# A change to a kernel

A Trainium2 kernel in raw Bass. Each change is traced through the code before it is run; then its result is given, and at the end why.

## The inputs

From the reference program:

~~~python
kernel_name = 'mk_conv_seq_d2_conv_nchw512_3912d8'
~~~

The reference program's inputs, by name, type and shape:

~~~text
x: float32 [8, 512, 32, 32]
L0_conv_Wq: float32 [512, 512]
L0_conv_bq: float32 [512]
L0_conv_Wk: float32 [512, 512]
L0_conv_bk: float32 [512]
L0_conv_Wv: float32 [512, 512]
L0_conv_bv: float32 [512]
L0_conv_Wo: float32 [512, 512]
L0_conv_bo: float32 [512]
L0_conv_Wsp: float32 [8, 512]
L0_conv_bsp: float32 [8]
L0_conv_Wse1: float32 [32, 512]
L0_conv_bse1: float32 [32]
L0_conv_Wse2: float32 [512, 32]
L0_conv_bse2: float32 [512]
L0_conv_gamma: float32 [512]
L0_conv_beta: float32 [512]
L1_conv_PE: float32 [32, 32, 32]
L1_conv_Wq: float32 [256, 512]
L1_conv_bq: float32 [256]
L1_conv_Wk: float32 [256, 512]
L1_conv_bk: float32 [256]
L1_conv_Wv: float32 [512, 512]
L1_conv_bv: float32 [512]
L1_conv_W1: float32 [512, 512]
L1_conv_b1: float32 [512]
L1_conv_W2: float32 [512, 512]
L1_conv_b2: float32 [512]
~~~

## The kernel

This version passes the check below. Parts that the changes do not touch are left out, as marked.

~~~python
from contextlib import ExitStack
import concourse.bass as bass
from concourse import mybir
F32 = mybir.dt.float32
F32R = mybir.dt.float32r
ALU = mybir.AluOpType
ACT = mybir.ActivationFunctionType
AX_X = mybir.AxisListType.X
P = 128
B, C, H, W = 8, 512, 32, 32
N = H * W
HALF = 512
NH = N // HALF
CC = C // P
HEADS = 8
PAIRS = HEADS // 2
D = C // HEADS
NT = N // P
TILES = 2 * NT
GT = TILES // NH
SE = C // 16
G = 7
# ... lines 23 to 25 left out
DQ = 32
QS1 = 2 * DQ
SCALE0 = D ** -0.5
SCALE1 = 1.0 / float(DQ) ** 0.5
FIRST = 0
MISH_TOP = 20.0
V0 = {name: i * CC for i, name in enumerate(["bq", "bk", "bv", "bo", "bse2", "gamma", "beta"])}
# ... lines 33 to 35 left out
def spread(n):
    cell = [i * G // n for i in range(n)]
    return [(cell.index(g), n - cell[::-1].index(g)) for g in range(G)]
def layer0(nc, x, w_qkv, w_out, vec, w_sp, b_sp, w_se1, b_se1, w_se2, ident_d, mask_d, y):
    with ExitStack() as ctx:
        def sb(name, shape, dt=F32):
            return ctx.enter_context(nc.sbuf_tensor(name, shape, dt))
        def ps(name, shape):
            return ctx.enter_context(nc.psum_tensor(name, shape, F32))
        def sem(name):
            return ctx.enter_context(nc.semaphore(name))
        ident = sb("ident0", [P, P])
# ... lines 48 to 61 stand in the diff
        yt = sb("yt", [P, CC, N])
        rstd = sb("rstd", [P, N])
        gate = sb("gate", [HEADS, N])
        rows = sb("rows", [HEADS, G, W])
        cells = sb("cells", [HEADS, G, G])
        wide = sb("wide", [HEADS, G, W])
        mrow = sb("mrow", [HEADS, 3, N])
        pooled = sb("pooled", [P, CC])
# ... lines 70 to 78 stand in the diff
        k2 = [sb(f"k2_{j}", [D + 4, N], F32R) for j in range(2)]
        vt = sb("vt0", [P, NT, P])
        prob = sb("prob", [P, 2, N])
        pt = sb("pt", [P, 2, NT, HALF])
        nmax = sb("nmax0", [P, TILES])
        zsum = sb("zsum0", [P, TILES])
        zinv = sb("zinv0", [P, TILES])
        zrow = sb("zrow", [P, HALF])
# ... lines 87 to 97 stand in the diff
        y_out = sem("y_out")
        sp_ps = sem("sp_ps")
        sp_e = sem("sp_e")
        mask_ok = sem("mask_ok")
        pool_ok = sem("pool_ok")
# ... lines 103 to 112 stand in the diff
        exp_ok = sem("exp_ok")
        t_ps = sem("t_ps")
        pt_a, pt_d = sem("pt_a"), sem("pt_d")
        zinv_ok = sem("zinv_ok")
        o_ps = sem("o_ps")
        zrow_ok = sem("zrow_ok")
# ... lines 119 to 125 left out
        dchain = sem("dchain0")
        COPIES = 6 * 16
        def vec_at(name, c):
# ... lines 129 to 134 stand in the diff
                for dst, src in ((ident, ident_d), (wo, w_out), (vecs, vec), (wsp, w_sp), (bsp[:, 0:1], b_sp),
# ... lines 136 to 142 stand in the diff
                    sp.dma_start(mask_d[:, 0:3, :], mrow[:]).then_inc(mask_out, 16)
                    sp.dma_start(mask_d[:, 3:4, :], mrow[:, 2:3, :]).then_inc(mask_out, 16)
# ... lines 145 to 204 stand in the diff
                    for g in range(NH):
# ... lines 206 to 228 stand in the diff
                            pe.matmul(halves(ps_s[j], g), q1[j][:, t * P:(t + 1) * P], halves(k1[j], g),
                                      start=True, stop=False)
                            mm = pe.matmul(halves(ps_s[j], g), q2[j][:, t * P:(t + 1) * P], halves(k2[j], g),
                                           start=False, stop=True)
                        mm.then_inc(s_ps, 1)
                    def turn(i):
                        pe.wait_ge(exp_ok, it * TILES + i + 1)
                        for h, copied in ((0, pt_a), (1, pt_d)):
                            if i:
                                pe.wait_ge(copied, it * TILES + i)
                            for m in range(4 * h, 4 * h + 4):
                                mm = pe.transpose(ps_t[:, m * P:(m + 1) * P], prob[:, i % 2, m * P:(m + 1) * P],
# ... lines 241 to 304 stand in the diff
                                      lambda c: attn[:, c, :], wo_ps)
# ... lines 306 to 325 stand in the diff
                    act.activation(sez[:], sez[:], ACT.Exp, scale=-1.0).then_inc(see_ok, 1)
                def gated(k):
                    act.wait_ge(cw_ok, k + 1)
# ... lines 329 to 346 stand in the diff
                            act.wait_ge(t_ps, (it * TILES + i) * 2 - 2)
                        act.activation(prob[:, i % 2, :], ps_s[i % 2][:], ACT.Exp, bias=nmax[:, i:i + 1],
                                       accum_out=zsum[:, i:i + 1]).then_inc(exp_ok, 1)
                    def copy_t(i):
                        act.wait_ge(t_ps, (it * TILES + i) * 2 + 1)
                        q = i // 2 % 4
                        act.activation(pt[:, i % 2, 0:4, q * P:(q + 1) * P],
                                       ps_t[:, 0:HALF].rearrange("p (m n) -> p m n", m=4),
                                       ACT.Identity).then_inc(pt_a, 1)
                    def copy_z(g):
# ... lines 357 to 396 stand in the diff
                        act.wait_ge(nrm_ok, b * CC + c + 1)
                        act.activation(yt[:, c, :], yt[:, c, :], ACT.Identity, bias=vec_at("beta", c),
                                       scale=vec_at("gamma", c)).then_inc(res_ok, 1)
                    for c in range(CC):
                        act.wait_ge(res_ok, b * CC + c + 1)
                        act.dma_start(y[bass.ds(b, 1), :, c, :].rearrange("o p n -> (o p) n"),
                                      yt[:, c, :]).then_inc(y_out, 16)
            @block.vector
            def _(dve):
                ch = [0]
                STEPS = 8
                def link(ins, k):
# ... lines 409 to 426 stand in the diff
                    for i, (lo, hi) in enumerate(bins(H)):
                        last = dve.tensor_reduce(rows[:, i, :], pixels[:, :, lo:hi], AX_X, ALU.add)
                    link(last, k)
                    for first in (0, 1):
                        n = bins(H)[first][1] - bins(H)[first][0]
                        last = dve.tensor_scalar(rows[:, first::2, :], rows[:, first::2, :], 1.0 / n, None, ALU.mult)
                    link(last, k)
                    for i, (lo, hi) in enumerate(bins(W)):
                        last = dve.tensor_reduce(cells[:, :, i:i + 1], rows[:, :, lo:hi], AX_X, ALU.add)
                    link(last, k)
                    for first in (0, 1):
                        n = bins(W)[first][1] - bins(W)[first][0]
                        last = dve.tensor_scalar(cells[:, :, first::2], cells[:, :, first::2], 1.0 / n, 0.5,
                                                 ALU.mult, ALU.is_gt)
                    link(last, k)
                    for lo, hi, i in ((*s, i) for i, s in enumerate(spread(W))):
                        last = dve.tensor_copy(wide[:, :, lo:hi], cells[:, :, i:i + 1].broadcast_to([HEADS, G, hi - lo]))
                    link(last, k)
                    for r, (scale, bias) in enumerate(((-NEG_HI, NEG_HI), (-NEG_LO, NEG_LO), (1.0, 0.0))):
                        grid = mrow[:, r, :].rearrange("p (h w) -> p h w", h=H)
                        for i, (lo, hi) in enumerate(spread(H)):
                            last = dve.tensor_scalar(grid[:, lo:hi, :],
# ... lines 449 to 469 stand in the diff
                                          negate=True).then_inc(max_ok, 1)
                    def copy_t(i):
                        q = i // 2 % 4
                        dve.wait_ge(t_ps, (it * TILES + i) * 2 + 2)
                        dve.tensor_copy(pt[:, i % 2, 4:8, q * P:(q + 1) * P],
# ... lines 475 to 518 stand in the diff
                        dve.wait_ge(wo_ps, b * CC + c + 1)
                        if c == 0:
                            dve.wait_ge(y_out, b * CC * 16 + 1)
                        dve.scalar_tensor_tensor(yt[:, c, :], ps_s[c % 2][:], vec_at("bo", c), xf[:, c, :],
                                                 ALU.add, ALU.add).then_inc(y_ok, 1)
# ... lines 524 to 537 stand in the diff
            return ctx.enter_context(nc.sbuf_tensor(name, shape, dt))
        def ps(name, shape):
            return ctx.enter_context(nc.psum_tensor(name, shape, F32))
        def sem(name):
            return ctx.enter_context(nc.semaphore(name))
        w1 = sb("w1", [P, CC, C])
        w2 = sb("w2", [P, CC, C])
        vecs = sb("vecs1", [P, len(V1) * CC])
        bv = sb("bv1", [P, C])
        pos = sb("pos", [P, N])
        wpair = [sb(f"wpair1_{u}", [P, CC, 2 * P]) for u in range(2)]
        xin = sb("xin", [P, CC, N])
        full = sb("full1", [P, N])
        high = sb("high1", [P, N], F32R)
        low = sb("low1", [P, N], F32R)
        ks = [[sb(f"ks{u}_{j}", [P, N], F32R) for j in range(2)] for u in range(2)]
        qs = [[sb(f"qs{u}_{j}", [P, N], F32R) for j in range(2)] for u in range(2)]
        vt = [sb(f"vt1_{u}", [P, NT, P]) for u in range(2)]
        vs = sb("vs", [P, 2, 2, D])
        prob = sb("prob1", [P, 2, 2, N])
        attn = sb("attn1", [P, CC, N])
        hid = sb("hid1", [P, CC, N])
# ... lines 560 to 565 left out
        nmax = sb("nmax1", [P, TILES])
        nms = sb("nms", [P, TILES])
        zsum = sb("zsum1", [P, TILES])
        zinv = sb("zinv1", [P, TILES])
        ps_s = [ps(f"ps1_s{i}", [P, N]) for i in range(2)]
        ps_o = ps("ps1_o", [P, N])
        ps_p = ps("ps1_p", [P, N])
        const_in = sem("const1_in")
        x_in = sem("x1_in")
        r_in = sem("r1_in")
        w_in = [sem("w1_in0"), sem("w1_in1")]
        op_in = sem("op_in")
        out_done = sem("out_done")
        qk_ps = sem("qk1_ps")
        v_ps = sem("v1_ps")
        full_ok, high_ok, low_ok = sem("full1_ok"), sem("high1_ok"), sem("low1_ok")
        v_ok = sem("v1_ok")
        s_ps = sem("s1_ps")
        max_ok = sem("max1_ok")
        nms_ok = sem("nms_ok")
        exp_ok = sem("exp1_ok")
        zinv_ok = sem("zinv1_ok")
# ... lines 588 to 600 left out
        def halves(t, g):
            return t[:, g * HALF:(g + 1) * HALF]
        with nc.Block() as block:
            @block.sync
            def _(sp):
                for dst, src in ((w1, w1_d), (w2, w2_d), (vecs, vec), (pos, pe_d)):
                    sp.dma_start(dst[:], src).then_inc(const_in, 16)
                sp.dma_start(bv[:], bv_d.partition_broadcast(P)).then_inc(const_in, 16)
                for u in range(2):
                    sp.dma_start(wpair[u][:], w_qkv[u]).then_inc(w_in[u], 16)
                sp.dma_start(xin[:], y[0]).then_inc(x_in, 16)
                def operands(k, u):
                    sp.wait_ge(low_ok, k + 1)
                    for j in range(2):
                        q = slice(DQ * j, DQ * j + DQ)
                        kk = slice(QS1 + DQ * j, QS1 + DQ * j + DQ)
                        for quad, (q_part, k_part) in enumerate(((high, high), (high, low), (low, high), (low, low))):
                            own = slice(quad * DQ, quad * DQ + DQ)
                            sp.dma_start(qs[u][j][own, :].bitcast(F32), q_part[q, :].bitcast(F32)).then_inc(op_in, 16)
                            sp.dma_start(ks[u][j][own, :].bitcast(F32), k_part[kk, :].bitcast(F32)).then_inc(op_in, 16)
                def weights(k, u):
                    sp.wait_ge(v_ps, k + 1)
                    sp.dma_start(wpair[u % 2][:], w_qkv[(u + 2) % PAIRS]).then_inc(w_in[u % 2], 16)
                operands(0, 0)
                weights(0, 0)
                sp.sem_inc(out_done, 1)
                with sp.Fori(0, B) as b:
                    nxt = sp.snap((b + 1) % B)
                    for u in range(PAIRS):
                        k = sp.snap(b * PAIRS + u + 1)
                        operands(k, (u + 1) % 2)
                        if u == 0:
                            sp.wait_ge(out_done, b * CC * 16 + 1)
                            sp.dma_start(res[:], y[bass.ds(b, 1)].rearrange("o p c n -> (o p) c n")).then_inc(r_in, 16)
                        weights(k, (u + 1) % PAIRS)
                        if u == PAIRS - 2:
                            sp.dma_start(xin[:], y[bass.ds(nxt, 1)].rearrange("o p c n -> (o p) c n")).then_inc(x_in, 16)
                    for c in range(CC):
                        sp.wait_ge(res_ok, b * CC + c + 2)
                        sp.dma_start(out[bass.ds(b, 1), c * P:(c + 1) * P, :].rearrange("o p n -> (o p) n"),
                                     res[:, c, :]).then_inc(out_done, 16)
                sp.wait_ge(out_done, B * CC * 16 + 1)
                sp.wait_ge(x_in, (B + 1) * 16)
                for u in range(2):
                    sp.wait_ge(w_in[u], (B * PAIRS // 2 + 1 + (u == 0)) * 16)
                sp.wait_ge(op_in, (B * PAIRS + 1) * MOVES)
            @block.tensor
            def _(pe):
                def chunk_product(dst, w, src, done):
                    for g in range(NH):
                        for c in range(CC):
                            mm = pe.matmul(halves(dst, g), w(c), halves(src(c), g), start=c == 0, stop=c == CC - 1)
                    mm.then_inc(done, 1)
                def qk_quarter(k, u, n):
# ... lines 655 to 658 left out
                    if n == 3:
                        mm.then_inc(qk_ps, 1)
                def v_tiles(k, u, tiles):
# ... lines 662 to 665 left out
                    if m == NT - 1:
                        mm.then_inc(v_ps, 1)
                def scores(it, u, t):
                    for j in range(2):
                        pe.wait_ge(exp_ok, it * TILES + 2 * t + j + 1)
                        for g in range(NH):
                            mm = pe.matmul(halves(ps_s[j], g), ks[u % 2][j][:, t * P:(t + 1) * P],
                                           halves(qs[u % 2][j], g), start=True, stop=True)
                        mm.then_inc(s_ps, 1)
# ... lines 675 to 743 left out
                def exps(it, t):
                    for j in range(2):
                        i = 2 * t + j
                        act.wait_ge(nms_ok, it * TILES + i + 1)
                        act.wait_ge(o_ps, it * NT + t + 1)
                        act.activation(prob[:, t % 2, j, :], ps_s[j][:], ACT.Exp, bias=nms[:, i:i + 1],
                                       scale=SCALE1, accum_out=zsum[:, i:i + 1]).then_inc(exp_ok, 1)
# ... lines 751 to 790 left out
                def pair_values(k, u):
                    dve.wait_ge(v_ps, k + 1)
                    dve.tensor_tensor(vt[u % 2][:], ps_p[:].rearrange("p (m n) -> p m n", m=NT),
                                      bv[:, u * P:(u + 1) * P].rearrange("p (o n) -> p o n", o=1)
                                      .broadcast_to([P, NT, P]), ALU.add).then_inc(v_ok, 1)
                def maxima(it, t):
                    for j in range(2):
                        i = 2 * t + j
                        dve.wait_ge(s_ps, it * TILES + i + 1)
                        dve.tensor_reduce(nmax[:, i:i + 1], ps_s[j][:], AX_X, ALU.max,
                                          negate=True).then_inc(max_ok, 1)
                        dve.wait_ge(max_ok, it * TILES + i + 1)
                        dve.tensor_scalar(nms[:, i:i + 1], nmax[:, i:i + 1], SCALE1, None,
                                          ALU.mult).then_inc(nms_ok, 1)
# ... lines 805 to 902 left out
~~~

## The check

Each version is built for the chip and then run in the instruction-level simulator with its race detector on. The run must end, and the outputs must be finite and agree with the reference within bounds. A version can fail by a data race, a semaphore race, a deadlock, NaN or inf, wrong values, a read of memory that it has not written, or a refusal by the build. The simulator fills memory that was never written with NaN and refuses most reads of bytes that still belong to an earlier tile.

## Change 1, to the kernel above

~~~diff
--- before.py
+++ after.py
@@ -48,14 +48,15 @@
         mean_w = sb("mean_w", [P, P])
         wo = sb("wo", [P, CC, C])
         vecs = sb("vecs0", [P, len(V0) * CC])
-        bq8 = sb("bq8", [P, CC])
+        bias = sb("bias", [P, 2])
         eps = sb("eps", [P, 1])
         wsp = sb("wsp", [P, CC, HEADS])
         bsp = sb("bsp", [HEADS, 2])
         wse1 = sb("wse1", [P, CC, SE])
         bse1 = sb("bse1", [SE, 1])
         wse2 = sb("wse2", [SE, C])
-        wpair = sb("wpair0", [P, CC, 3 * P])
+        wqk = sb("wqk", [P, CC, 2 * P])
+        wv = sb("wv", [P, CC, P])
         xraw = sb("xraw", [P, CC, N])
         xf = sb("xf", [P, CC, N])
         attn = sb("attn0", [P, CC, N])
@@ -70,9 +71,9 @@
         hid = sb("hid", [SE, 1])
         sez = sb("sez", [P, CC])
         cw = sb("cw", [P, CC])
-        full = sb("full", [P, N])
-        high = sb("high", [P, N], F32R)
-        low = sb("low", [P, N], F32R)
+        full = sb("full", [P, HALF])
+        high = [sb(f"qk_high{o}", [P, N], F32R) for o in range(2)]
+        low = [sb(f"qk_low{o}", [P, N], F32R) for o in range(2)]
         q1 = [sb(f"q1_{j}", [P, N], F32R) for j in range(2)]
         k1 = [sb(f"k1_{j}", [P, N], F32R) for j in range(2)]
         q2 = [sb(f"q2_{j}", [D + 4, N], F32R) for j in range(2)]
@@ -87,11 +88,11 @@
         ps_s = [ps(f"ps_s{i}", [P, N]) for i in range(2)]
         ps_t = ps("ps_t", [P, N])
         ps_o = ps("ps_o", [P, HALF])
-        ps_z = ps("ps_z", [P, HALF])
+        ps_p = ps("ps_p", [P, HALF])
         const_in = sem("const_in")
         const_ok = sem("const_ok")
         x_in = sem("x_in")
-        w_in = sem("w_in")
+        wqk_in, wv_in = sem("wqk_in"), sem("wv_in")
         mask_out = sem("mask_out")
         mask_in = sem("mask_in")
         q_in, k_in = sem("q_in"), sem("k_in")
@@ -103,10 +104,12 @@
         se1_ps, hid_ok, se2_ps, sez_ok, see_ok = (sem(n) for n in ("se1_ps", "hid_ok", "se2_ps", "sez_ok", "see_ok"))
         cw_ok = sem("cw_ok")
         xf_ok = sem("xf_ok")
-        q_ps, k_ps, v_ps = sem("q_ps"), sem("k_ps"), sem("v_ps")
+        qk_ps = sem("qk_ps")
         full_ok = sem("full_ok")
         high_ok = sem("high_ok")
         low_ok = sem("low_ok")
+        bias_ok = sem("bias_ok")
+        v_ps = sem("v_ps")
         v_ok = sem("v_ok")
         s_ps = sem("s_ps")
         max_ok = sem("max_ok")
@@ -129,6 +132,14 @@
             return vecs[:, V0[name] + c:V0[name] + c + 1]
         def halves(t, g):
             return t[:, g * HALF:(g + 1) * HALF]
+        V_AT = (0, 1)
+        QK_AT = {i: [] for i in range(TILES)}
+        for n in range(4 * CC):
+            QK_AT[2 + n // 2 if n < 4 else n].append((n // CC, n % CC))
+        SP_AT = {i: QK_AT[i] for i in range(GT)}
+        POOL_AT = {2 * c + 2: c for c in range(CC)}
+        SQUEEZE_AT, EXCITE_AT, GATE_AT = 10, 12, 13
+        ENDS = {i: n for i in range(TILES) for n, c in QK_AT[i] if c == CC - 1}
         with nc.Block() as block:
             @block.sync
             def _(sp):
@@ -136,7 +147,12 @@
                                  (wse1, w_se1), (bse1, b_se1), (wse2, w_se2)):
                     sp.dma_start(dst[:] if dst is not bsp else dst, src).then_inc(const_in, 16)
                 sp.dma_start(xraw[:], x[0]).then_inc(x_in, 16)
-                sp.dma_start(wpair[:], w_qkv[0]).then_inc(w_in, 16)
+                def load_qk(pair):
+                    sp.dma_start(wqk[:], w_qkv[pair, :, :, 0:2 * P].rearrange("o p c n -> (o p) c n")).then_inc(wqk_in, 16)
+                def load_v(pair):
+                    sp.dma_start(wv[:], w_qkv[pair, :, :, 2 * P:].rearrange("o p c n -> (o p) c n")).then_inc(wv_in, 16)
+                load_qk(slice(0, 1))
+                load_v(slice(0, 1))
                 sp.wait_ge(const_ok, 1)
                 def gates(k, nxt):
                     sp.wait_ge(mask_ok, k + 1)
@@ -145,60 +161,68 @@
                     sp.wait_ge(xf_ok, k + 1)
                     sp.dma_start(xraw[:], x[nxt].rearrange("o p c n -> (o p) c n")).then_inc(x_in, 16)
                     sp.wait_ge(mask_out, (k + 1) * 32)
-                def project(k, p, nxt):
-                    sp.wait_ge(low_ok, k * 2 + 1)
+                def operands(k, p, nxt):
+                    if k is not FIRST:
+                        sp.wait_ge(s_ps, k * TILES)
+                    sp.wait_ge(low_ok, k * 4 + 2)
                     for j in range(2):
                         own = slice(D * j, D * j + D)
-                        sp.dma_start(q1[j][0:D, :].bitcast(F32), high[own, :].bitcast(F32)).then_inc(q_in, 16)
-                        sp.dma_start(q1[j][D:P, :].bitcast(F32), low[own, :].bitcast(F32)).then_inc(q_in, 16)
-                        sp.dma_start(q2[j][0:D, :].bitcast(F32), high[own, :].bitcast(F32)).then_inc(q_in, 16)
+                        sp.dma_start(q1[j][0:D, :].bitcast(F32), high[0][own, :].bitcast(F32)).then_inc(q_in, 16)
+                        sp.dma_start(q1[j][D:P, :].bitcast(F32), low[0][own, :].bitcast(F32)).then_inc(q_in, 16)
+                        sp.dma_start(q2[j][0:D, :].bitcast(F32), high[0][own, :].bitcast(F32)).then_inc(q_in, 16)
                     for j in range(2):
                         one = mask_d[bass.ds(p * 2 + j, 1)].rearrange("o r n -> (o r) n")
                         sp.dma_start(q2[j][D:D + 2, :].bitcast(F32), one[0:2, :]).then_inc(mask_in, 16)
                         sp.dma_start(k2[j][D:D + 2, :].bitcast(F32), one[2:4, :]).then_inc(mask_in, 16)
                         sp.dma_start(k2[j][D + 2:D + 4, :].bitcast(F32), one[0:2, :]).then_inc(mask_in, 16)
-                    sp.wait_ge(low_ok, k * 2 + 2)
+                    sp.wait_ge(low_ok, k * 4 + 4)
                     for j in range(2):
                         own = slice(D * j, D * j + D)
-                        sp.dma_start(k1[j][0:D, :].bitcast(F32), high[own, :].bitcast(F32)).then_inc(k_in, 16)
-                        sp.dma_start(k1[j][D:P, :].bitcast(F32), high[own, :].bitcast(F32)).then_inc(k_in, 16)
-                        sp.dma_start(k2[j][0:D, :].bitcast(F32), low[own, :].bitcast(F32)).then_inc(k_in, 16)
-                    sp.wait_ge(v_ps, k + 1)
-                    sp.dma_start(wpair[:], w_qkv[nxt].rearrange("o p c n -> (o p) c n")).then_inc(w_in, 16)
+                        sp.dma_start(k1[j][0:D, :].bitcast(F32), high[1][own, :].bitcast(F32)).then_inc(k_in, 16)
+                        sp.dma_start(k1[j][D:P, :].bitcast(F32), high[1][own, :].bitcast(F32)).then_inc(k_in, 16)
+                        sp.dma_start(k2[j][0:D, :].bitcast(F32), low[1][own, :].bitcast(F32)).then_inc(k_in, 16)
+                    load_qk(nxt)
+                    sp.wait_ge(v_ps, k * 2 + 2)
+                    load_v(nxt)
                 gates(0, slice(1, 2))
-                project(0, 0, slice(1, 2))
+                operands(0, 0, slice(1, 2))
                 with sp.Fori(0, B) as b:
                     ahead = sp.snap((b + 2) % B)
                     with sp.Fori(0, PAIRS - 1) as p:
                         nxt = sp.snap((p + 2) % PAIRS)
-                        project(sp.snap(b * PAIRS + p + 1), p + 1, bass.ds(nxt, 1))
+                        operands(sp.snap(b * PAIRS + p + 1), p + 1, bass.ds(nxt, 1))
                     gates(sp.snap(b + 1), bass.ds(ahead, 1))
-                    project(sp.snap(b * PAIRS + PAIRS), 0, slice(1, 2))
+                    operands(sp.snap(b * PAIRS + PAIRS), 0, slice(1, 2))
                 sp.wait_ge(y_out, B * CC * 16 + 1)
                 sp.wait_ge(x_in, (B + 2) * 16)
-                sp.wait_ge(w_in, (B * PAIRS + 2) * 16)
+                sp.wait_ge(wqk_in, (B * PAIRS + 2) * 16)
+                sp.wait_ge(wv_in, (B * PAIRS + 2) * 16)
                 sp.wait_ge(mask_in, (B * PAIRS + 1) * COPIES)
                 sp.wait_ge(q_in, (B * PAIRS + 1) * COPIES)
                 sp.wait_ge(k_in, (B * PAIRS + 1) * COPIES)
             @block.tensor
             def _(pe):
-                def spatial(k):
-                    pe.wait_ge(x_in, (k + 1) * 16)
-                    for g in range(NH):
-                        for c in range(CC):
-                            mm = pe.matmul(halves(ps_s[0][0:HEADS], g), wsp[:, c, :], halves(xraw[:, c, :], g),
-                                           start=c == 0, stop=c == CC - 1)
-                    mm.then_inc(sp_ps, 1)
+                def spatial(k, g, c):
+                    if c == 0:
+                        if g:
+                            pe.wait_ge(sp_e, k * 2 + 1)
+                        elif k is not FIRST:
+                            pe.wait_ge(v_ok, (k * PAIRS) * 2)
+                        pe.wait_ge(x_in, (k + 1) * 16)
+                    mm = pe.matmul(ps_p[0:HEADS, :], wsp[:, c, :], halves(xraw[:, c, :], g),
+                                   start=c == 0, stop=c == CC - 1)
+                    if c == CC - 1:
+                        mm.then_inc(sp_ps, 1)
                 def squeeze(k):
-                    pe.wait_ge(pool_ok, k + 1)
-                    for c in range(CC):
-                        mm = pe.matmul(ps_s[1][0:SE, 0:1], wse1[:, c, :], pooled[:, c:c + 1],
+                    pe.wait_ge(pool_ok, (k + 1) * CC)
+                    for c in range(CC):
+                        mm = pe.matmul(ps_p[0:SE, 0:1], wse1[:, c, :], pooled[:, c:c + 1],
                                        start=c == 0, stop=c == CC - 1)
                     mm.then_inc(se1_ps, 1)
                 def excite(k):
                     pe.wait_ge(hid_ok, k + 1)
                     for c in range(CC):
-                        mm = pe.matmul(ps_s[1][:, HALF + c:HALF + c + 1], wse2[:, c * P:(c + 1) * P], hid[:],
+                        mm = pe.matmul(ps_p[:, 1 + c:2 + c], wse2[:, c * P:(c + 1) * P], hid[:],
                                        start=True, stop=True)
                     mm.then_inc(se2_ps, 1)
                 def chunk_product(dst, w, src, done):
@@ -206,23 +230,31 @@
                         for c in range(CC):
                             mm = pe.matmul(halves(dst, g), w(c), halves(src(c), g), start=c == 0, stop=c == CC - 1)
                     mm.then_inc(done, 1)
-                def queries(k):
-                    pe.wait_ge(w_in, (k + 1) * 16)
-                    chunk_product(ps_s[0], lambda c: wpair[:, c, 0:P], lambda c: xf[:, c, :], q_ps)
-                def keys(k):
-                    chunk_product(ps_s[1], lambda c: wpair[:, c, P:2 * P], lambda c: xf[:, c, :], k_ps)
-                def pair_values(k):
-                    pe.wait_ge(full_ok, k * 2 + 1)
-                    for m in range(NT):
+                def quarter(k, n, c, dst):
+                    if n == 0 and c == 0:
+                        pe.wait_ge(wqk_in, (k + 1) * 16)
+                    mm = pe.matmul(dst, wqk[:, c, n // NH * P:(n // NH + 1) * P], halves(xf[:, c, :], n % NH),
+                                   start=c == 0, stop=c == CC - 1)
+                    if c == CC - 1:
+                        mm.then_inc(qk_ps, 1)
+                def queries_keys(k):
+                    for n in range(4):
                         for c in range(CC):
-                            mm = pe.matmul(ps_s[0][:, m * P:(m + 1) * P], xf[:, c, m * P:(m + 1) * P],
-                                           wpair[:, c, 2 * P:3 * P], start=c == 0, stop=c == CC - 1)
-                    mm.then_inc(v_ps, 1)
-                def attend(it, first, rest):
+                            quarter(k, n, c, halves(ps_s[n // NH], n % NH))
+                def attend(it, last):
+                    def values(g):
+                        if g:
+                            pe.wait_ge(v_ok, it * 2 + 1)
+                        else:
+                            pe.wait_ge(wv_in, (it + 1) * 16)
+                            pe.wait_ge(zrow_ok, it * NH + 1)
+                        for m in range(4):
+                            for c in range(CC):
+                                mm = pe.matmul(ps_p[:, m * P:(m + 1) * P], xf[:, c, (4 * g + m) * P:(4 * g + m + 1) * P],
+                                               wv[:, c, :], start=c == 0, stop=c == CC - 1)
+                        mm.then_inc(v_ps, 1)
                     def scores(i):
                         j, t = i % 2, i // 2
-                        if i == 0:
-                            pe.wait_ge(v_ok, it + 1)
                         if i >= 2:
                             pe.wait_ge(exp_ok, it * TILES + i - 1)
                         for g in range(NH):
@@ -241,64 +273,84 @@
                                                   ident[:])
                             mm.then_inc(t_ps, 1)
                     def weigh(g):
-                        last = GT * g + GT - 1
-                        pe.wait_ge(pt_a, it * TILES + last + 1)
-                        pe.wait_ge(pt_d, it * TILES + last + 1)
+                        end = GT * g + GT - 1
+                        pe.wait_ge(pt_a, it * TILES + end + 1)
+                        pe.wait_ge(pt_d, it * TILES + end + 1)
                         if g:
                             pe.wait_ge(at_ok, it * NH + g)
+                        else:
+                            pe.wait_ge(v_ok, it * 2 + 2)
                         for m in range(NT):
                             for j in range(2):
                                 own = slice(D * j, D * j + D)
                                 pe.matmul(ps_o[own, :], vt[:, m, own], pt[:, j, m, :],
                                           start=m == 0, stop=m == NT - 1)
-                        pe.wait_ge(zinv_ok, it * TILES + last + 1)
+                        pe.wait_ge(zinv_ok, it * TILES + end + 1)
+                        if last:
+                            pe.wait_ge(*((sez_ok, b + 2) if g else (sp_e, b * 2 + 4)))
+                        else:
+                            pe.wait_ge(full_ok, (it + 1) * 4 + 2 * g + 2)
                         for t in range(GT // 2):
                             for j in range(2):
                                 i = GT * g + 2 * t + j
-                                mm = pe.matmul(ps_z[D * j:D * j + D, t * P:(t + 1) * P],
+                                mm = pe.matmul(ps_p[D * j:D * j + D, t * P:(t + 1) * P],
                                                zinv[:, i:i + 1].broadcast_to([P, D]), ident[:],
                                                start=True, stop=True)
                         mm.then_inc(o_ps, 1)
+                    def filler(i):
+                        if i in V_AT:
+                            values(V_AT.index(i))
+                        elif last:
+                            if i in SP_AT:
+                                for n, c in SP_AT[i]:
+                                    spatial(b + 1, n, c)
+                            if i == SQUEEZE_AT:
+                                pe.wait_ge(zrow_ok, it * NH + 2)
+                                squeeze(b + 1)
+                            if i == EXCITE_AT:
+                                excite(b + 1)
+                        else:
+                            for n, c in QK_AT[i]:
+                                if c == 0 and n == 0:
+                                    pe.wait_ge(v_ok, it * 2 + 2)
+                                elif c == 0 and n == 2:
+                                    pe.wait_ge(zrow_ok, it * NH + 2)
+                                elif c == 0:
+                                    pe.wait_ge(full_ok, (it + 1) * 4 + n)
+                                quarter(it + 1, n, c, ps_p[:])
                     pe.wait_ge(q_in, (it + 1) * COPIES)
+                    pe.wait_ge(mask_in, (it + 1) * COPIES)
                     pe.wait_ge(k_in, (it + 1) * COPIES)
-                    pe.wait_ge(mask_in, (it + 1) * COPIES)
                     scores(0)
-                    scores(1)
-                    for i in range(TILES - 1):
-                        if i >= 1 and i != GT:
+                    for i in range(TILES):
+                        if i < TILES - 1 and i != GT:
                             scores(i + 1)
+                        if i != GT:
+                            filler(i)
                         turn(i)
+                        if i == GT:
+                            filler(i)
                         if i == GT - 1:
                             scores(i + 2)
                             weigh(0)
-                    pe.wait_ge(exp_ok, it * TILES + TILES - 1)
-                    first()
-                    turn(TILES - 1)
-                    rest()
                     weigh(1)
                 pe.wait_ge(const_in, 8 * 16)
                 pe.wait_ge(const_ok, 1)
-                spatial(0)
+                for g in range(NH):
+                    for c in range(CC):
+                        spatial(FIRST, g, c)
+                pe.wait_ge(sp_e, 2)
                 squeeze(0)
                 excite(0)
                 pe.wait_ge(xf_ok, 1)
-                pe.wait_ge(sp_e, 1)
-                queries(0)
-                keys(0)
-                pair_values(0)
+                queries_keys(0)
                 with pe.Fori(0, B) as b:
                     with pe.Fori(0, PAIRS - 1) as p:
-                        it = pe.snap(b * PAIRS + p)
-                        attend(it, lambda: queries(it + 1), lambda: keys(it + 1))
-                        pair_values(it + 1)
+                        attend(pe.snap(b * PAIRS + p), False)
                     it = pe.snap(b * PAIRS + PAIRS - 1)
-                    attend(it, lambda: spatial(b + 1), lambda: squeeze(b + 1))
-                    excite(b + 1)
-                    pe.wait_ge(sp_e, b + 2)
+                    attend(it, True)
                     pe.wait_ge(at_ok, (b + 1) * NH * PAIRS)
                     for o in range(CC):
-                        if o == 1:
-                            pe.wait_ge(sez_ok, b + 2)
                         if o >= 2:
                             pe.wait_ge(y_ok, b * CC + o - 1)
                         chunk_product(ps_s[o % 2], lambda c: wo[:, c, o * P:(o + 1) * P],
@@ -306,20 +358,18 @@
                     pe.wait_ge(y_ok, (b + 1) * CC)
                     chunk_product(ps_t, lambda c: mean_w[:], lambda c: yt[:, c, :], mean_ps)
                     pe.wait_ge(xf_ok, b + 2)
-                    queries(it + 1)
-                    keys(it + 1)
+                    queries_keys(it + 1)
                     pe.wait_ge(sq_ok, (b + 1) * CC)
                     chunk_product(ps_t, lambda c: mean_w[:], lambda c: attn[:, c, :], var_ps)
-                    pair_values(it + 1)
             @block.scalar
             def _(act):
-                def spatial(k):
-                    act.wait_ge(sp_ps, k + 1)
-                    act.activation(gate[:], ps_s[0][0:HEADS, :], ACT.Exp, bias=bsp[:, 1:2],
+                def spatial(k, g):
+                    act.wait_ge(sp_ps, k * 2 + g + 1)
+                    act.activation(halves(gate, g), ps_p[0:HEADS, :], ACT.Exp, bias=bsp[:, 1:2],
                                    scale=-1.0).then_inc(sp_e, 1)
                 def squeeze(k):
                     act.wait_ge(se1_ps, k + 1)
-                    act.activation(hid[:], ps_s[1][0:SE, 0:1], ACT.Relu, bias=bse1[:],
+                    act.activation(hid[:], ps_p[0:SE, 0:1], ACT.Relu, bias=bse1[:],
                                    scale=1.0 / N).then_inc(hid_ok, 1)
                 def excite(k):
                     act.wait_ge(sez_ok, k + 1)
@@ -329,18 +379,28 @@
                     for c in range(CC):
                         last = act.activation(xf[:, c, :], xraw[:, c, :], ACT.Identity, scale=cw[:, c:c + 1])
                     last.then_inc(xf_ok, 1)
-                def queries(k, p):
-                    act.wait_ge(q_ps, k + 1)
-                    if k is not FIRST:
-                        act.wait_ge(low_ok, k * 2)
-                    act.activation(full[:], ps_s[0][:], ACT.Identity, bias=bq8[:, bass.ds(p, 1)],
-                                   scale=SCALE0).then_inc(full_ok, 1)
-                def keys(k, p):
-                    act.wait_ge(k_ps, k + 1)
-                    act.wait_ge(low_ok, k * 2 + 1)
-                    act.activation(full[:], ps_s[1][:], ACT.Identity,
-                                   bias=vecs[:, bass.ds(p + V0["bk"], 1)]).then_inc(full_ok, 1)
-                def attend(it, steps):
+                def biases(p):
+                    act.activation(bias[:, 0:1], vecs[:, bass.ds(p + V0["bq"], 1)], ACT.Identity, scale=SCALE0)
+                    act.activation(bias[:, 1:2], vecs[:, bass.ds(p + V0["bk"], 1)], ACT.Identity).then_inc(bias_ok, 1)
+                def quarter(k, n, src):
+                    if n == 0:
+                        act.wait_ge(bias_ok, k + 1)
+                    act.wait_ge(qk_ps, k * 4 + n + 1)
+                    if n or k is not FIRST:
+                        act.wait_ge(low_ok, k * 4 + n)
+                    if n < NH:
+                        ins = act.activation(full[:], src, ACT.Identity, bias=bias[:, 0:1], scale=SCALE0)
+                    else:
+                        ins = act.activation(full[:], src, ACT.Identity, bias=bias[:, 1:2])
+                    ins.then_inc(full_ok, 1)
+                def queries_keys(k):
+                    for n in range(4):
+                        quarter(k, n, halves(ps_s[n // NH], n % NH))
+                def attend(it, p, last):
+                    def values(g):
+                        act.wait_ge(v_ps, it * 2 + g + 1)
+                        act.activation(vt[:, 4 * g:4 * g + 4, :], ps_p[:].rearrange("p (m n) -> p m n", m=4),
+                                       ACT.Identity).then_inc(v_ok, 1)
                     def exps(i):
                         act.wait_ge(max_ok, it * TILES + i + 1)
                         if i >= 2:
@@ -357,40 +417,48 @@
                         act.wait_ge(o_ps, it * NH + g + 1)
                         if g:
                             act.wait_ge(mul_ok, it * NH + g)
-                        act.activation(zrow[:], ps_z[:], ACT.Identity).then_inc(zrow_ok, 1)
+                        act.activation(zrow[:], ps_p[:], ACT.Identity).then_inc(zrow_ok, 1)
                     exps(0)
-                    for i in range(TILES - 1):
-                        exps(i + 1)
-                        copy_t(i)
+                    biases(0 if last else p + 1)
+                    for i in range(TILES):
+                        if i < TILES - 1:
+                            exps(i + 1)
                         if i == GT:
                             copy_z(0)
-                    steps[0]()
-                    copy_t(TILES - 1)
-                    steps[1]()
+                        if i in V_AT:
+                            values(V_AT.index(i))
+                        elif not last and i in ENDS:
+                            quarter(it + 1, ENDS[i], ps_p[:])
+                        elif last and i in SP_AT and i in ENDS:
+                            spatial(b + 1, ENDS[i])
+                        elif last and i == SQUEEZE_AT:
+                            squeeze(b + 1)
+                        elif last and i == GATE_AT:
+                            excite(b + 1)
+                        copy_t(i)
                     copy_z(1)
-                act.sem_inc(y_out, 1)
                 act.wait_ge(const_in, 8 * 16)
                 act.wait_ge(const_ok, 1)
-                spatial(0)
+                for g in range(NH):
+                    spatial(0, g)
                 squeeze(0)
                 excite(0)
+                act.sem_inc(y_out, 1)
+                act.sem_inc(zrow_ok, 1)
                 gated(0)
-                queries(FIRST, 0)
-                keys(FIRST, 0)
+                biases(0)
+                queries_keys(FIRST)
                 with act.Fori(0, B) as b:
                     with act.Fori(0, PAIRS - 1) as p:
-                        it = act.snap(b * PAIRS + p)
-                        attend(it, [lambda: queries(it + 1, p + 1), lambda: keys(it + 1, p + 1)])
+                        attend(act.snap(b * PAIRS + p), p, False)
                     it = act.snap(b * PAIRS + PAIRS - 1)
-                    attend(it, [lambda: spatial(b + 1), lambda: squeeze(b + 1)])
-                    excite(b + 1)
+                    attend(it, None, True)
                     act.wait_ge(y_ok, (b + 1) * CC)
                     gated(b + 1)
                     for c in range(CC):
                         act.wait_ge(cen_ok, b * CC + c + 1)
                         act.activation(attn[:, c, :], yt[:, c, :], ACT.Square).then_inc(sq_ok, 1)
-                    queries(it + 1, 0)
-                    keys(it + 1, 0)
+                    queries_keys(it + 1)
                     act.wait_ge(var_ps, b + 1)
                     act.activation(rstd[:], ps_t[:], ACT.Sqrt, bias=eps[:]).then_inc(std_ok, 1)
                     for c in range(CC):
@@ -409,18 +477,18 @@
                     ch[0] += 1
                     ins.then_inc(dchain, 1)
                     dve.wait_ge(dchain, k * STEPS + ch[0])
-                def pool(k):
+                def pool(k, c):
                     dve.wait_ge(x_in, (k + 1) * 16)
-                    dve.tensor_reduce(pooled[:], xraw[:], AX_X, ALU.add).then_inc(pool_ok, 1)
+                    dve.tensor_reduce(pooled[:, c:c + 1], xraw[:, c, :], AX_X, ALU.add).then_inc(pool_ok, 1)
                 def excite(k):
                     dve.wait_ge(se2_ps, k + 1)
-                    dve.tensor_tensor(sez[:], ps_s[1][:, HALF:HALF + CC], vecs[:, V0["bse2"]:V0["bse2"] + CC],
+                    dve.tensor_tensor(sez[:], ps_p[:, 1:1 + CC], vecs[:, V0["bse2"]:V0["bse2"] + CC],
                                       ALU.add).then_inc(sez_ok, 1)
                     dve.wait_ge(see_ok, k + 1)
                     link(dve.tensor_scalar(sez[:], sez[:], 1.0, None, ALU.add), k)
                     dve.reciprocal(cw[:], sez[:]).then_inc(cw_ok, 1)
                 def mask(k):
-                    dve.wait_ge(sp_e, k + 1)
+                    dve.wait_ge(sp_e, (k + 1) * 2)
                     link(dve.tensor_scalar(gate[:], gate[:], 1.0, None, ALU.add), k)
                     link(dve.reciprocal(gate[:], gate[:]), k)
                     pixels = gate[:].rearrange("p (h w) -> p w h", h=H)
@@ -449,21 +517,14 @@
                                                      wide[:, i:i + 1, :].broadcast_to([HEADS, hi - lo, W]),
                                                      scale, bias, ALU.mult, ALU.add)
                     last.then_inc(mask_ok, 1)
-                def split(n, last_in):
-                    dve.wait_ge(full_ok, n)
-                    if last_in is not None:
-                        dve.wait_ge(*last_in)
-                    dve.tensor_copy(high[:], full[:]).then_inc(high_ok, 1)
-                    dve.wait_ge(high_ok, n)
-                    dve.tensor_tensor(low[:], full[:], high[:].bitcast(F32), ALU.subtract).then_inc(low_ok, 1)
-                def queries(k):
-                    split(k * 2 + 1, (k_in, k * COPIES) if k is not FIRST else None)
-                def keys(k):
-                    split(k * 2 + 2, (q_in, (k + 1) * COPIES))
-                def pair_values(k):
-                    dve.wait_ge(v_ps, k + 1)
-                    dve.tensor_copy(vt[:].rearrange("p m n -> p (m n)"), ps_s[0][:]).then_inc(v_ok, 1)
-                def attend(it, p, steps):
+                def split(k, n):
+                    own = (n // NH, n % NH)
+                    dve.wait_ge(full_ok, k * 4 + n + 1)
+                    dve.tensor_copy(halves(high[own[0]], own[1]), full[:]).then_inc(high_ok, 1)
+                    dve.wait_ge(high_ok, k * 4 + n + 1)
+                    dve.tensor_tensor(halves(low[own[0]], own[1]), full[:], halves(high[own[0]], own[1]).bitcast(F32),
+                                      ALU.subtract).then_inc(low_ok, 1)
+                def attend(it, p, last):
                     def maxima(i):
                         dve.wait_ge(s_ps, it * TILES + i + 1)
                         dve.tensor_reduce(nmax[:, i:i + 1], ps_s[i % 2][:], AX_X, ALU.max,
@@ -475,44 +536,46 @@
                                         ps_t[:, HALF:N].rearrange("p (m n) -> p m n", m=4)).then_inc(pt_d, 1)
                         dve.reciprocal(zinv[:, i:i + 1], zsum[:, i:i + 1]).then_inc(zinv_ok, 1)
                     def place(g):
-                        dve.wait_ge(zrow_ok, it * NH + g + 1)
+                        dve.wait_ge(zrow_ok, it * NH + g + 2)
                         dst = attn[:, bass.ds(p, 1), g * HALF:(g + 1) * HALF].rearrange("p o n -> p (o n)")
                         dve.tensor_tensor(dst, ps_o[:], zrow[:], ALU.mult).then_inc(mul_ok, 1)
                         dve.wait_ge(mul_ok, it * NH + g + 1)
                         dve.tensor_scalar(dst, dst, vecs[:, bass.ds(p + V0["bv"], 1)], None,
                                           ALU.add).then_inc(at_ok, 1)
                     maxima(0)
-                    for i in range(TILES - 1):
-                        maxima(i + 1)
-                        copy_t(i)
+                    for i in range(TILES):
+                        if i < TILES - 1:
+                            maxima(i + 1)
                         if i == GT:
                             place(0)
-                    steps[0]()
-                    copy_t(TILES - 1)
-                    steps[1]()
+                        if last and i in POOL_AT:
+                            pool(b + 1, POOL_AT[i])
+                        if last and i == GATE_AT:
+                            excite(b + 1)
+                        if not last and i - 1 in ENDS:
+                            split(it + 1, ENDS[i - 1])
+                        copy_t(i)
+                    if not last:
+                        split(it + 1, 3)
                     place(1)
                 dve.memset(mean_w[:], 1.0 / C)
                 dve.memset(eps[:], 1e-5)
                 for j in range(2):
                     dve.memset(q2[j][D:D + 4, :].bitcast(F32), 1.0)
                 dve.wait_ge(const_in, 8 * 16)
-                dve.tensor_scalar(bq8[:], vecs[:, V0["bq"]:V0["bq"] + CC], SCALE0, None, ALU.mult)
                 dve.tensor_scalar(bsp[:, 1:2], bsp[:, 0:1], -1.0, None, ALU.mult).then_inc(const_ok, 1)
-                pool(0)
+                for c in range(CC):
+                    pool(0, c)
                 excite(0)
                 mask(0)
-                queries(FIRST)
-                keys(FIRST)
-                pair_values(0)
+                for n in range(4):
+                    split(0, n)
                 with dve.Fori(0, B) as b:
                     with dve.Fori(0, PAIRS - 1) as p:
-                        it = dve.snap(b * PAIRS + p)
-                        attend(it, p, [lambda: queries(it + 1), lambda: keys(it + 1)])
-                        pair_values(it + 1)
+                        attend(dve.snap(b * PAIRS + p), p, False)
                     it = dve.snap(b * PAIRS + PAIRS - 1)
-                    attend(it, PAIRS - 1, [lambda: pool(b + 1), lambda: None])
                     ch[0] = 0
-                    excite(b + 1)
+                    attend(it, PAIRS - 1, True)
                     mask(b + 1)
                     assert ch[0] == STEPS, ch[0]
                     for c in range(CC):
@@ -524,14 +587,13 @@
                     dve.wait_ge(mean_ps, b + 1)
                     for c in range(CC):
                         dve.tensor_tensor(yt[:, c, :], yt[:, c, :], ps_t[:], ALU.subtract).then_inc(cen_ok, 1)
-                    queries(it + 1)
-                    keys(it + 1)
+                    for n in range(4):
+                        split(it + 1, n)
                     dve.wait_ge(std_ok, b + 1)
                     dve.reciprocal(rstd[:], rstd[:]).then_inc(inv_ok, 1)
                     dve.wait_ge(inv_ok, b + 1)
                     for c in range(CC):
                         dve.tensor_tensor(yt[:, c, :], yt[:, c, :], rstd[:], ALU.mult).then_inc(nrm_ok, 1)
-                    pair_values(it + 1)
 def layer1(nc, y, w_qkv, w1_d, w2_d, vec, bv_d, pe_d, out):
     with ExitStack() as ctx:
         def sb(name, shape, dt=F32):
~~~

### Trace

1. The hunks, in order.
- Allocation: `bq8` becomes `bias` [P,2]. `wpair` is split into `wqk` and `wv`. `full` shrinks to HALF; `high` and `low` become two full-width tiles each. `ps_z` becomes `ps_p`, one bank.
- Semaphores: `w_in` becomes `wqk_in`/`wv_in`; `q_ps`/`k_ps` become `qk_ps`; `bias_ok` is added.
- Schedule tables: V_AT, QK_AT, SP_AT, POOL_AT, ENDS.
- Sync: `project` becomes `operands`, with waits on `s_ps`, `low_ok` and `v_ps`.
- Tensor: spatial, squeeze, excite, q/k quarters and values become fillers in `attend`, all on `ps_p`. `pair_values` is gone.
- Scalar: `biases`, `quarter`, `values` inside `attend`, and a `zrow_ok` pre-increment.
- Vector: pool per chunk, `split(k, n)`, `place` with an offset of 2, `pair_values` gone.

2. Space. PSUM: `ps_s` 2 x 2 banks, `ps_t` 2, `ps_o` 1, `ps_p` 1, so 8 banks. SBUF: weights are unchanged (4096 + 2048 = 6144 bytes per partition), `full` gives back 2048, and `high` plus `low` add 8192. The printed tiles come to roughly 201 KiB: xraw, xf, attn, yt 64; pt 32; q/k operands 32; high/low 16; mrow 12; wo 8; prob 8; the rest about 29. The Trainium skill's SBUF page puts the usable size at about 208 KiB, so this fits.

3. Tables. TILES = 16, GT = 8, CC = 4. QK_AT[2] and [3] hold the four chunks of quarter 0, 4..7 quarter 1, 8..11 quarter 2, 12..15 quarter 3. ENDS = {3:0, 7:1, 11:2, 15:3}. SP_AT covers 2..7, ending at 3 and 7.

4. Can `values(0)` overwrite `ps_p` before the last read? It waits `zrow_ok >= it*2+1`. With the initial `act.sem_inc(zrow_ok, 1)` and two increments per attend, that means `copy_z(1)` of it-1 has finished. `values(1)` waits `v_ok >= it*2+1`, i.e. the copy of half 0. Quarter 0 waits `v_ok >= it*2+2`. Quarter 1 waits `full_ok >= (it+1)*4+1`. Weigh(0) waits `full_ok` +2. Quarter 2 at i=8 waits `zrow_ok >= it*2+2`, copy_z(0). Quarter 3 waits +3 and weigh(1) waits +4. Each `ps_p` reuse has its reader's semaphore.

5. Last pair. spatial(b+1, 0) waits `v_ok >= (b+1)*8`, equal to it*2+2 for it = 4b+3. Half 1 waits `sp_e >= 2(b+1)+1`; weigh(0) waits `sp_e >= 2b+4`. Squeeze at 10 waits `zrow_ok`, excite at 12 waits `hid_ok`, and weigh(1) waits `sez_ok >= b+2`. The bank passes cleanly from one user to the next.

6. Could the interleaving deadlock mid-attend? At i=0 PE issues scores(1) and then values(0). ACT does exps(0), exps(1), values(0), with DVE maxima ahead. At i=7 PE issues scores(9), needing exp(7), then weigh(0), needing quarter 1 on ACT at i=7, whose `low_ok >= k*4+1` comes from DVE split 0 at i=4. At i=8 DVE does maxima(9), place(0), then split 1, and PE's weigh(0) needs none of these. ACT quarter 3 at i=15 needs split 2, done by DVE at i=12. At i=13 of a last pair ACT runs exps(14), which needs maxima(14), issued before DVE's excite. No cycle here.

7. Operand tiles. `operands(k)` overwrites q1..k2 after `s_ps >= k*16`, all scores of pair k-1. `split(it+1, 0)` overwrites `high[0]`; it follows `full_ok`, hence a PE quarter issued after PE waited `q_in` and `k_in` for pair `it`, so the copies have landed. `full` is rewritten only after `low_ok >= k*4+n`. `bias` is written per pair: 1 from the prologue, one per attend, so `bias_ok >= k+1` matches.

8. `vt`. ACT's values writes it after `v_ps`, and PE issued those matmuls after the earlier weigh(1). The Trainium skill's TensorE page says matmuls complete in program order, so the old reads are finished.

9. Weight loads. `load_qk(nxt)` follows `low_ok >= k*4+4`, so quarters of k are done with `wqk`. `load_v(nxt)` follows `sp.wait_ge(v_ps, k * 2 + 2)`, i.e. values of pair k are done. First trip: k=0 waits 2, supplied inside attend(0), whose q/k copies were issued earlier in the same call. Middle trip: b=0's closing call has k=4 and waits 10, supplied by attend(4) in batch 1; SP stalls there, but its copies for attend(4) are already issued.

10. Does that hold on the last trip? At b=7 the closing call is `operands(sp.snap(b * PAIRS + PAIRS), 0, slice(1, 2))`, k = 32, so SP waits `v_ps >= 66`. The only incrementer of `v_ps` is `mm.then_inc(v_ps, 1)` in `values`, called twice per attend through V_AT = (0, 1). Attend runs for it = 0..31, which gives 64.

11. Is there a later call that supplies the missing two? Formerly `pair_values(it + 1)` ran after the last attend and gave `v_ps` its count for k = 32, matching the old wait k+1 = 33. Both that call and its definition are removed. After `chunk_product(ps_t, ..., var_ps)` the tensor body ends and the next line is `@block.scalar`. `queries_keys(it + 1)` still runs for k = 32, so `low_ok` reaches 132 and SP gets past those waits, issues `load_qk`, and then stands at `v_ps >= 66` with the counter at 64.

12. Anything sooner? Wait values for `wqk_in` and `wv_in`, (B*PAIRS+2)*16 = 544, agree with 34 loads each, which confirms that the last `load_v` is expected yet unreachable. `place` waits `it*2+g+2`, consistent with the extra increment. Vector links: excite 1 plus mask 7 = 8 = STEPS, with `ch[0] = 0` moved ahead of the attend that contains excite. No earlier race showed in the printed lines.

13. Weighing. The shared bank `ps_p` looks riskiest, yet each handover has a wait. The certain fault is the final SP wait for 66 against 64 increments, on every schedule. The other engines should finish and SP should never leave its last `operands`, so the forecast is a hang.

Verdict before the run: it deadlocks (chance of passing: 4 in 100).

### Result

The version deadlocked.

~~~text
DeadlockException: Deadlock detected!
simulate(): machine quiescent with 5 timeline(s) still parked — deadlock:
  The program has branches, so an instruction said to be still to come may never run.
  Core 0: SP is stuck at I-236 (DMACopy, kernel.py:153): v_ps (Sem126) is 64 and must be >= 66. Everything found on this core that adds to it has run; PE I-812 (Matmult, kernel.py:253) is the last in program order.
  Core 0: PL is stuck at I-2610 (EventSemaphore): barrier_Pool_Activation_PE_DVE_SP_gather (Sem96) is 3 and must be >= 4. SP I-2607 (Drain, just before kernel.py:669) would add 1, but comes 7 instructions after I-236, where SP is stuck; 4 more instructions would add to it.
  Core 0: ACT is stuck at I-2602 (EventSemaphore): barrier_Pool_Activation_PE_DVE_SP_release (Sem97) is 0 and must be >= 1. PL I-2611 (EventSemaphore) would add 4, but comes 1 instruction after I-2610, where PL is stuck; 1 more instruction would add to it.
  Core 0: PE is stuck at I-2604 (EventSemaphore, just before kernel.py:719): barrier_Pool_Activation_PE_DVE_SP_release (Sem97) is 0 and must be >= 1. PL I-2611 (EventSemaphore) would add 4, but comes 1 instruction after I-2610, where PL is stuck; 1 more instruction would add to it.
  Core 0: DVE is stuck at I-2606 (EventSemaphore, just before kernel.py:838): barrier_Pool_Activation_PE_DVE_SP_release (Sem97) is 0 and must be >= 1. PL I-2611 (EventSemaphore) would add 4, but comes 1 instruction after I-2610, where PL is stuck; 1 more instruction would add to it.
~~~

## Trying a fix

Steps 10 and 11 found it: SP's `v_ps` stands at 64 against 66, since k = 32 has no attend. The refill of `wv` must wait only for pair k-1; at the head of `operands(k)` that is `k * 2`, at most 64. One load fewer then reaches `wv_in`.

~~~diff
--- before.py
+++ after.py
@@ -164,4 +164,6 @@
                 def operands(k, p, nxt):
                     if k is not FIRST:
+                        sp.wait_ge(v_ps, k * 2)
+                        load_v(bass.ds(p, 1))
                         sp.wait_ge(s_ps, k * TILES)
                     sp.wait_ge(low_ok, k * 4 + 2)
@@ -183,6 +185,4 @@
                         sp.dma_start(k2[j][0:D, :].bitcast(F32), low[1][own, :].bitcast(F32)).then_inc(k_in, 16)
                     load_qk(nxt)
-                    sp.wait_ge(v_ps, k * 2 + 2)
-                    load_v(nxt)
                 gates(0, slice(1, 2))
                 operands(0, 0, slice(1, 2))
@@ -197,5 +197,5 @@
                 sp.wait_ge(x_in, (B + 2) * 16)
                 sp.wait_ge(wqk_in, (B * PAIRS + 2) * 16)
-                sp.wait_ge(wv_in, (B * PAIRS + 2) * 16)
+                sp.wait_ge(wv_in, (B * PAIRS + 1) * 16)
                 sp.wait_ge(mask_in, (B * PAIRS + 1) * COPIES)
                 sp.wait_ge(q_in, (B * PAIRS + 1) * COPIES)
~~~

The largest wait on `v_ps` is now 64, which 32 attends supply. Loads of `wv` number 1 + 32 = 33, so the final wait is 528, and attend(it) still finds (it + 1) * 16. The argument `p` names the pair of k. The load for a batch's first pair now follows `gates`, which needs nothing from it. Space is unchanged. The remaining risk is a race or wrong values in layer 1 or the final comparison, hidden by the hang. Chance of passing: 88 in 100.

The patched version passed the check.

The run confirms that the patched version ends, without a race and with values within bounds; it was not run on a chip. The patch cures the fault: each refill of `wv` still waits for the last products that read it. One phrase needs correction: "for a batch's first pair now follows `gates`" leaves out batch 0, whose load stays before `gates(0, slice(1, 2))`. For later batches, the overlap of that load with `gates` is given up.

## Why change 1 failed

A wait can be met only if the increments it counts exist on the last trip too. The rule is arithmetic in the code, and the run bears it out. Before the change, the products of pair k+1 were made one pair ahead, as far ahead as the sync engine's `project` calls, so both ended at k = 32. A chip would hang too: the Trainium skill on debugging hangs names unsatisfiable semaphore waits as a cause.

The trace in hindsight. The forecast was right, and for the real cause; steps 10 and 11 decided it. Recounted, `low_ok` does reach 33*4 = 132, and in the failing version both weight semaphores do expect 34 loads, or 544. The first result settles that every increment of `v_ps` had run and that the other engines got through their bodies to the barrier, as step 13 expected. It also bears out step 6, which found no cycle inside `attend`. The patched version passed, so the hang hid no second fault that this check finds.

To carry over. When a software-pipelined product for pair k+1 is moved into the loop pass that consumes it, recount every wait on its semaphore at the last trip, above all in the prefetch code of another engine that still runs one pair ahead.
